# A change to a kernel

A Trainium2 kernel in raw Bass. Each change is traced through the code before it is run; then its result is given, and at the end why.

## The inputs

The reference program's inputs, by name, type and shape:

~~~text
x: float32 [8, 256, 1024]
itok_B_2_6: int32 [8]
itok_B_1_7: int32 [8]
L0_cond_W_gate: float32 [2752, 1024]
L0_cond_W_up: float32 [2752, 1024]
L0_cond_W_down: float32 [1024, 2752]
L0_cond_A_gate: float32 [1, 16, 16, 1024]
L0_cond_B_gate: float32 [1, 16, 2752, 16]
L0_cond_A_up: float32 [1, 16, 16, 1024]
L0_cond_B_up: float32 [1, 16, 2752, 16]
L0_cond_A_down: float32 [1, 16, 16, 2752]
L0_cond_B_down: float32 [1, 16, 1024, 16]
L1_cond_weight: float32 [1024, 1024]
L1_cond_bias: float32 [1024]
L1_cond_lora_a_weights: float32 [8, 16, 1024]
L1_cond_lora_b_weights: float32 [8, 1024, 16]
L1_cond_scaling_factors: float32 [8]
~~~

## The kernel

This version passes the check below. Parts that the changes do not touch are left out, as marked.

~~~python
from contextlib import ExitStack
import concourse.bass as bass
from concourse import mybir
F32 = mybir.dt.float32
F32R = mybir.dt.float32r
ACT = mybir.ActivationFunctionType
ALU = mybir.AluOpType
P = 128
Q = 32
# ... lines 10 to 15 stand in the diff
        self.before, self.body, self.turns = before, body, turns
        self.total = before + turns * body + after
    def at(self, h, s, n):
        if s is BEFORE:
            return h * self.total + n
        if s is AFTER:
            return h * self.total + (self.before + self.turns * self.body + n)
        return h * self.total + s * self.body + (self.before + n)
def build(nc, x, l0_index, l1_index, w_gate, w_up, w_down, a_gate, b_gate, a_up, b_up, a_down, b_down,
          w_out, bias_in, a_out, b_out, scale_in, out):
    NB, NS, H = x.shape
    F = w_gate.shape[0]
    R = a_gate.shape[2]
    HALVES = 2
    BH = NB // HALVES
    T = BH * NS
    TT = 512
    NT = T // TT
    KT = H // P
    HQ = H // NQ
    FB = 256
    TURNS = F // FB - 1
    MR = F % FB // NQ * NQ // 2
    QR = MR // Q
    ADDS = KT + 1
    assert (NS, TT, 2 * R, F % FB, F // FB) == (256, 2 * NS, Q, 2 * MR, 10) and MR == 96
    assert l0_index.shape[0] == NB and NT == 2 and KT == 8
    tokens = x.rearrange("b s h -> (b s) h")
    out_tokens = out.rearrange("b s h -> (b s) h")
    with ExitStack() as ctx:
        def sbuf(name, shape, dtype=F32):
            return ctx.enter_context(nc.sbuf_tensor(name, shape, dtype))
        def sem(name):
            return ctx.enter_context(nc.semaphore(name))
        X = sbuf("X", [P, 2, KT, T], F32R)
        acc = sbuf("acc", [P, ADDS, T])
        act = sbuf("act", [P, 2, 2, T], F32R)
        Wd = sbuf("Wd", [P, 2, 2, KT, P], F32R)
        Wk = [sbuf(f"Wk{j}", [P, 2, KT, P], F32R) for j in range(2)]
        raw = [sbuf(f"raw{j}", [P, 1024]) for j in range(RAW)]
# ... lines 56 to 62 stand in the diff
        stage = [sbuf(f"stage{j}", [P, 16, 64]) for j in range(2)]
        bias = sbuf("bias", [P, KT])
# ... lines 65 to 68 left out
        ps = [ctx.enter_context(nc.psum_tensor(f"ps{j}", [P, T], F32)) for j in range(4)]
        raw_full = [sem(f"raw_full{j}") for j in range(RAW)]
        turned_full = [sem(f"turned_full{j}") for j in range(TURNED)]
        hi_full = [sem(f"hi_full{j}") for j in range(TURNED)]
        lo_full = [sem(f"lo_full{j}") for j in range(TURNED)]
        wk_used = [[sem(f"wk_used{j}{g}") for g in range(2)] for j in range(2)]
        ad_loaded, ad_turned, ad_hi, ad_full = (sem(n) for n in ("ad_loaded", "ad_turned", "ad_hi", "ad_full"))
        unit_done = [[sem(f"unit_done{w}{c}") for c in range(2)] for w in range(2)]
        silu_done = [sem(f"silu_done{c}") for c in range(2)]
        mult_done = [sem(f"mult_done{c}") for c in range(2)]
        act_hi = [sem(f"act_hi{c}") for c in range(2)]
        act_full = [sem(f"act_full{c}") for c in range(2)]
# ... lines 81 to 111 stand in the diff
            return 2 + i % 2
# ... lines 113 to 122 stand in the diff
                    return [sp.value_load(flat[:, bass.ds(h * BH + b, 1)], min_val=0, max_val=rows - 1)
                            for b in range(BH)]
                l0 = indices(l0_index, a_gate.shape[1])
                l1 = indices(l1_index, a_out.shape[0])
                def slot(s, n):
# ... lines 128 to 141 stand in the diff
                def load_rows(s, n, w, group, step, nq):
                    buf, full = slot(s, n)
# ... lines 144 to 160 left out
                def load_b_pair(s, n, b_all, index, p):
                    buf, full = slot(s, n)
                    for b in range(2):
                        src = b_all[bass.ds(index[2 * p + b], 1), :, :].rearrange("o (i j) r -> (o i) (j r)", i=Q)
                        for m in range(2):
                            sp.dma_start(buf[0:Q, b * 512 + m * 256:b * 512 + (m + 1) * 256],
# ... lines 167 to 188 stand in the diff
                    load_rows(s, 4, w_up, (b + 1) * (FB // Q), 2, nq)
                    load_b(s, 5, b_up, (b + 1) * FB, 2 * nq)
# ... lines 191 to 205 stand in the diff
                load_b(BEFORE, 13, b_up, 0, 8)
                load_rows(BEFORE, 14, w_gate, 1, 2, NQ)
# ... lines 208 to 210 left out
                load_turn(AFTER, TURNS, QR)
                load_down(AFTER, 8, 0, (BLOCKS - 1) * FB, QR)
# ... lines 213 to 220 stand in the diff
                    factor = scale_in.rearrange("(n o) -> n o", o=1)[bass.ds(l1[b], 1), :]
                    sp.dma_start(buf[0:Q, b:b + 1], factor.to_broadcast([Q, 1]),
                                 allow_slow_non_contiguous=True).then_inc(full, 16)
# ... lines 224 to 228 left out
        def places(item, g, j, m, k_out=0):
            src, ks = turned[j], slice(4 * g, 4 * g + 4)
            if item in ("G", "U", "O"):
                wk = Wk[{"G": 0, "U": 1, "O": k_out % 2}[item]]
                return (src[:, 0:KT * m].rearrange("p (k m) -> p k m", k=KT)[:, ks, :],
                        [wk[:, 0, ks, 0:m]], wk[:, 1, ks, 0:m])
            if item in ("Agu0", "Agu1", "Al"):
                wk = Wk[0 if item == "Agu0" else 1][:, 0, ks, :].rearrange("p k (w l r) -> p k w l r", w=2, l=2)
                return (src[:, 0:512].rearrange("p (k w r) -> p k w r", k=KT, w=2)[:, ks, :, :],
                        [wk[:, :, :, 0, :]], wk[:, :, :, 1, :])
            if item in ("D0", "D1"):
                e = int(item[1])
                hi_lo = [Wd[0:m, g, l, :, e * 64:(e + 1) * 64].rearrange("p k (q i) -> p q k i", q=2)
                         for l in range(2)]
                return (src[0:m, g * 512:(g + 1) * 512].rearrange("p (q k i) -> p q k i", q=2, k=KT),
                        [hi_lo[0]], hi_lo[1])
            if item in ("Bg", "Bu"):
                w, nq = "gu".index(item[1]), m // Q
                rows = [Bf[r * Q:(r + 1) * Q, w, g, :, 0:m].rearrange("p w (q i) -> p w q i", q=nq)
# ... lines 248 to 253 stand in the diff
            home = Wk[0][:, p] if item[1] == "d" else Wd[:, 0, p]
            rows = [home[r * Q:(r + 1) * Q, ks, :].rearrange("p k (q i) -> p q k i", q=NQ) for r in range(3)]
            return (src[0:Q, :].rearrange("p (q k i) -> p q k i", q=NQ, k=KT)[:, :, ks, :], rows[0:2], rows[2])
# ... lines 257 to 288 stand in the diff
                        for home in homes:
# ... lines 290 to 306 stand in the diff
                def t_high(w, n):
                    eng.wait_ge(t_masked, h * T_CHAINS + n + 1)
                    nc.scalar.activation(Tm[w][0:Q, :], work[w][0:Q, :], ACT.Copy)
                    nc.scalar.activation(Tm[w][2 * Q:3 * Q, :], work[w][0:Q, :], ACT.Copy).then_inc(t_hi, 1)
                def turn(s, b, m):
# ... lines 312 to 320 left out
                    hi(s, 5, "Bu", b + 1, m)
# ... lines 322 to 345 stand in the diff
                act_high(0, BLOCKS - 1)
# ... lines 347 to 352 left out
                act_high(1, BLOCKS - 1)
# ... lines 354 to 368 stand in the diff
                hi(AFTER, 17, "Bl1")
# ... lines 370 to 376 stand in the diff
                            eng.dma_start(rows.rearrange("(t i) m -> i t m", i=Q),
                                          stage[m][q * Q:(q + 1) * Q, :, :]).then_inc(out_stored[m], 16)
                for k in range(KT):
                    if k + 2 < KT:
                        hi(AFTER, 18 + k, "O", k + 2)
                    if k % 2 and k > 1:
# ... lines 383 to 391 stand in the diff
            eng.affine_select(out=parity[:, :, 0], in_=parity[:, :, 0], compare_op=ALU.is_ge, fill=0.0,
                              base=R - 1, pattern=[[0, 2]], channel_multiplier=-1).then_inc(pick_set, 1)
            eng.affine_select(out=parity[:, :, 1], in_=parity[:, :, 1], compare_op=ALU.is_ge, fill=0.0,
                              base=-R, pattern=[[0, 2]], channel_multiplier=1).then_inc(pick_set, 1)
            eng.wait_ge(pick_set, 3)
            nc.gpsimd.tensor_scalar(pick_half[:, :], pick[:, :], 0.5, None, ALU.mult).then_inc(pick_ready, 1)
            with eng.Fori(0, HALVES) as h:
                def lo(s, n, item, at=0, m=P):
                    j, before = turned_at(h, s, n)
                    across = item[0] == "B"
# ... lines 402 to 408 stand in the diff
                        if item == "scale":
                            nc.gpsimd.tensor_tensor(home, homes[0], pick[:, 2 * g:2 * g + 2],
                                                    ALU.mult).then_inc(lo_full[j], 1)
                        else:
                            nc.gpsimd.tensor_tensor(home, src, homes[0].bitcast(F32),
                                                    ALU.subtract).then_inc(lo_full[j], 1)
                        if across:
                            item_full(eng, h, s, n, granules=g + 1)
                def ad_low(b, m):
# ... lines 418 to 439 stand in the diff
                lo(AFTER, 8, "D0", m=MR)
# ... lines 441 to 443 left out
                lo(AFTER, 11, "Bd1")
# ... lines 445 to 451 stand in the diff
                lo(AFTER, 17, "Bl1")
                for k in range(2, KT):
# ... lines 454 to 474 stand in the diff
                            src[0:nq * Q, :].rearrange("p (g c i) -> p c g i", g=16, c=2))
# ... lines 476 to 482 left out
                    elif item == "scale":
                        last = nc.vector.tensor_copy(dst[0:Q, 0:BH], src[0:Q, 0:BH])
                    else:
                        last = nc.vector.transpose(
# ... lines 487 to 502 stand in the diff
                    eng.wait_ge(act_hi[c], h * BLOCKS + b + 1)
                    nc.vector.tensor_tensor(act[:, c, 1, :], work[c][:, :], act[:, c, 0, :].bitcast(F32),
                                            ALU.subtract).then_inc(act_full[c], 1)
                def t_sum(src, w, n, factors):
# ... lines 507 to 512 left out
                    last.then_inc(t_masked, 1)
                def t_low(w, n):
                    eng.wait_ge(t_hi, h * T_CHAINS + n + 1)
                    nc.vector.tensor_tensor(Tm[w][Q:2 * Q, :], work[w][0:Q, :], Tm[w][0:Q, :].bitcast(F32),
                                            ALU.subtract).then_inc(t_full, 1)
# ... lines 518 to 524 stand in the diff
                def turn(s, b, nq):
# ... lines 526 to 534 left out
                    turn_item(s, 5, "Bu", nq)
# ... lines 536 to 569 stand in the diff
                turn(AFTER, TURNS, QR)
# ... lines 571 to 579 left out
                turn_item(AFTER, AL, "Al")
# ... lines 581 to 589 stand in the diff
                    add_down(b, i)
# ... lines 591 to 597 left out
                eng.wait_ge(bias_loaded, NQ * 16)
# ... lines 599 to 618 stand in the diff
                def tok(p):
                    return slice(p * TT, (p + 1) * TT)
# ... lines 621 to 628 left out
                def over_width(dst, j, m, item, stop=False):
                    for k in range(KT):
# ... lines 631 to 637 stand in the diff
                            last.then_inc(wk_used[j][k // 4], 1)
# ... lines 639 to 642 left out
                def units(c, b, m, items, b_items):
# ... lines 644 to 652 stand in the diff
                        eng.wait_ge(t_full, h * T_CHAINS + w + 1)
                        adapter(dst, lambda p: Bf[:, w, c, p, 0:m], Tm[w]).then_inc(unit_done[w][c], 1)
                def down_tile(b, i, m, stop=True):
# ... lines 656 to 666 left out
                                         stop=(stop and c == 1))
# ... lines 668 to 675 stand in the diff
                    units(1, b, P, [(s, -2), (s, -1)], [(s, -5), (s, -3)])
                    units(0, b + 1, m, [(s, 2), (s, 4)], [(s, 3), (s, 5)])
                    down_operands(s, b, 0)
# ... lines 679 to 700 stand in the diff
                b = BLOCKS - 1
# ... lines 702 to 719 stand in the diff
                            eng.wait_ge(t_full, h * T_CHAINS + 3)
                            item_full(eng, h, AFTER, 10)
# ... lines 722 to 731 stand in the diff
                                          X[:, l, k, tok(p)], start=(k == 0 and l == 0),
                                          stop=(k == KT - 1 and l == 1))
                    if k % 4 == 3:
                        last.then_inc(wk_used[1][k // 4], 1)
# ... lines 736 to 746 stand in the diff
                            eng.wait_ge(t_full, h * T_CHAINS + 4)
                            item_full(eng, h, AFTER, 16)
                            item_full(eng, h, AFTER, 17)
                        adapter(ps[(k - 2) % 4], lambda p: Wd[0:3 * Q, 0, p, k - 2, :], Tm[0]
                                ).then_inc(out_done, 1)
# ... lines 752 to 773 left out
~~~

## The check

Each version is built for the chip and then run in the instruction-level simulator with its race detector on. The run must end, and the outputs must be finite and agree with the reference within bounds. A version can fail by a data race, a semaphore race, a deadlock, NaN or inf, wrong values, a read of memory that it has not written, or a refusal by the build. The simulator fills memory that was never written with NaN and refuses most reads of bytes that still belong to an earlier tile. The race detector takes semaphore waits and drains, with what follows from them, as order. Queue order serves between TensorE's matmuls and transposes, except in the row-tile case below; on another engine it does not order a compute instruction's write after an earlier compute instruction's read, whatever the distance. It also counts as data races, when nothing orders them, two engines on one PSUM bank and 32-partition quadrant, reads included; two matmuls from different row tiles of one tiling mode into one bank and quadrant; and two Pool instructions in which different Q7 cores both read or both write the same 16 partitions, the cores being counted from each operand's start partition. A wait on an engine's compute instruction covers its earlier compute instructions. Most reads of SBUF or PSUM bytes last written under another tensor's name are refused, padding included.

## Change 1, to the kernel above

~~~diff
--- before.py
+++ after.py
@@ -10,6 +10,7 @@
 NQ = P // Q
 RAW = 4
 TURNED = 2
+START = 1
 BEFORE, AFTER = "before", "after"
 class Tally:
     def __init__(self, before, body, after, turns):
@@ -56,7 +57,7 @@
         turned = [sbuf(f"turned{j}", [P, 1024]) for j in range(TURNED)]
         work = [sbuf(f"work{j}", [P, T]) for j in range(2)]
         Bf = sbuf("Bf", [96, 2, 2, 2, P], F32R)
-        Ad_raw = sbuf("Ad_raw", [P, 2, 64])
+        Ad_raw = sbuf("Ad_raw", [2 * Q, FB])
         Ad_turned = sbuf("Ad_turned", [P, 2, 2, Q])
         Ad = sbuf("Ad", [P, 2, 2, 2, Q], F32R)
         Tm = [sbuf(f"Tm{j}", [96, T], F32R) for j in range(2)]
@@ -81,31 +82,31 @@
         t_copied, t_summed, t_masked, t_hi, t_full = (sem(n) for n in (
             "t_copied", "t_summed", "t_masked", "t_hi", "t_full"))
         down_done, down_added = sem("down_done"), sem("down_added")
-        acc_zeroed, x_turned, x_hi, x_full = (sem(n) for n in ("acc_zeroed", "x_turned", "x_hi", "x_full"))
+        acc_set, x1_hi, x1_full = sem("acc_set"), sem("x1_hi"), sem("x1_full")
         out_done, out_added, out_turned = (sem(n) for n in ("out_done", "out_added", "out_turned"))
         out_stored = [sem(f"out_stored{m}") for m in range(2)]
         bias_loaded, pick_set, pick_ready = (sem(n) for n in ("bias_loaded", "pick_set", "pick_ready"))
         BLOCKS = TURNS + 2
-        RAW_BEFORE, TURN_ITEMS, RAW_AFTER = 16, 8, 24
+        ITEMS_BEFORE, TURN_ITEMS, ITEMS_AFTER = 16, 8, 24
         X_PIECES = 8
-        A_DMAS, DMAS = 4 * NQ, 4
-        AL, LAST = 12, 8
-        raw_dmas = {BEFORE: [A_DMAS] * NT + [DMAS] * (RAW_BEFORE - NT), "turn": [DMAS] * TURN_ITEMS,
-                    AFTER: [DMAS] * AL + [A_DMAS] + [DMAS] * (RAW_AFTER - AL - 1)}
+        AGU = [0, 5]
+        X_AT = [1, 2, 3, 4, 6, 7, 8, 9]
+        AL = 12
+        DMAS = 4
+        FIRST_ITEMS = ["Agu0", "x0", "x1", "x2", "x3", "Agu1", "x4", "x5", "x6", "x7", "G", "Bg", "U", "Bu"]
         WK_USED = [1 + 2 * BLOCKS + KT // 2, 1 + 2 * BLOCKS + 1 + KT // 2]
         DOWNS = BLOCKS * ADDS
         T_CHAINS = 4
-        def raw_loaded(h, s, n):
-            j = n % RAW
-            per = {part: sum(d[j::RAW]) * 16 for part, d in raw_dmas.items()}
-            part = s if isinstance(s, str) else "turn"
-            return Tally(per[BEFORE], per["turn"], per[AFTER], TURNS).at(h, s, sum(raw_dmas[part][j:n + 1:RAW]) * 16)
+        def in_ring(ring, h, s, n):
+            return n % ring, Tally(ITEMS_BEFORE // ring, TURN_ITEMS // ring, ITEMS_AFTER // ring, TURNS).at(
+                h, s, n // ring)
         def turned_at(h, s, n):
-            t = TURN_ITEMS // TURNED
-            return n % TURNED, Tally(t, t, RAW_AFTER // TURNED, TURNS).at(h, s, n // TURNED)
+            return in_ring(TURNED, h, s, n)
+        def by_vector(n, item):
+            return item[0] == "x" and n % 2 == 0
         def item_full(eng, h, s, n, granules=2):
             j, before = turned_at(h, s, n)
-            eng.wait_ge(lo_full[j], before * 2 + granules)
+            eng.wait_ge(lo_full[j], START + before * 2 + granules)
         def down_pair(b, i):
             if isinstance(b, int) and b == BLOCKS - 1:
                 return 2 if i == 0 else (2 + i) % 4
@@ -113,10 +114,6 @@
         block = ctx.enter_context(nc.Block())
         @block.sync
         def _(sp):
-            for q in range(NQ):
-                sp.dma_start(bias[q * Q:(q + 1) * Q, :],
-                             bias_in.rearrange("(q k i) -> q i k", q=NQ, k=KT)[q],
-                             allow_slow_non_contiguous=True).then_inc(bias_loaded, 16)
             with sp.Fori(0, HALVES) as h:
                 def indices(table, rows):
                     flat = table.rearrange("(o n) -> o n", o=1)
@@ -128,14 +125,10 @@
                     last = n - RAW
                     if s is BEFORE and last < 0:
                         for j in range(TURNED):
-                            sp.wait_ge(turned_full[j], turned_at(h, BEFORE, 0)[1])
-                    elif s is BEFORE and NT <= last < NT + X_PIECES:
-                        sp.wait_ge(x_turned, h * X_PIECES + (last - NT + 1))
+                            sp.wait_ge(turned_full[j], START + turned_at(h, BEFORE, 0)[1])
                     else:
-                        if s is BEFORE and last >= NT:
-                            last -= X_PIECES
                         j, before = turned_at(h, s, last)
-                        sp.wait_ge(turned_full[j], before + 1)
+                        sp.wait_ge(turned_full[j], START + before + 1)
                     return raw[n % RAW], raw_full[n % RAW]
                 def quadrants(nq):
                     return [(q, 0, 8) for q in range(nq)] if nq == 4 else [(0, 0, 8), (1, 0, 8), (2, 0, 4), (2, 4, 8)]
@@ -167,22 +160,19 @@
                                          src[:, m * 256:(m + 1) * 256]).then_inc(full, 16)
                 def load_a(s, n, parts):
                     buf, full = slot(s, n)
-                    for a_all, index, g, col in parts:
-                        for c in range(NQ):
-                            src = a_all[bass.ds(index, 1), :, c * HQ:(c + 1) * HQ].rearrange("o r m -> (o r) m")
-                            sp.dma_start(buf[c * Q + g * R:c * Q + (g + 1) * R, col:col + HQ], src
-                                         ).then_inc(full, 16)
+                    for g, (a_all, index) in enumerate(parts):
+                        sp.dma_start(buf[g * R:(g + 1) * R, :],
+                                     a_all[bass.ds(index, 1), :, :].rearrange("o r m -> (o r) m")
+                                     ).then_inc(full, 16)
                 def load_ad(f0, nq):
                     for b in range(BH):
-                        for q, lo, hi in quadrants(nq):
-                            src = a_down[0, bass.ds(l0[b], 1), :, bass.ds(f0 + q * 64 + 8 * lo, 8 * (hi - lo))]
-                            at = q * Q + b % 2 * R
-                            sp.dma_start(Ad_raw[at:at + R, b // 2, 8 * lo:8 * hi],
-                                         src.rearrange("o r m -> (o r) m")).then_inc(ad_loaded, 16)
+                        src = a_down[0, bass.ds(l0[b], 1), :, bass.ds(f0, nq * 64)]
+                        sp.dma_start(Ad_raw[b * R:(b + 1) * R, 0:nq * 64],
+                                     src.rearrange("o r m -> (o r) m")).then_inc(ad_loaded, 16)
                 def load_turn(s, b, nq):
                     load_down(s, 0, 0, b * FB, NQ)
                     load_down(s, 1, 1, b * FB, NQ)
-                    sp.wait_ge(ad_turned, h * BLOCKS + b)
+                    sp.wait_ge(ad_turned, START + h * BLOCKS + b)
                     load_ad(b * FB, NQ)
                     load_rows(s, 2, w_gate, (b + 1) * (FB // Q), 2, nq)
                     load_b(s, 3, b_gate, (b + 1) * FB, 2 * nq)
@@ -191,15 +181,15 @@
                     load_rows(s, 6, w_gate, (b + 1) * (FB // Q) + 1, 2, nq)
                     load_rows(s, 7, w_up, (b + 1) * (FB // Q) + 1, 2, nq)
                 for p in range(NT):
-                    load_a(BEFORE, p, [(a, l0[2 * p + b], b, w * HQ)
-                                       for w, a in enumerate((a_gate[0], a_up[0])) for b in range(2)])
-                for n in range(X_PIECES):
-                    first_col, first_token = n // 4 * 128, n % 4 * 256
-                    buf, full = slot(BEFORE, NT + n)
-                    for c in range(NQ):
-                        src = tokens[bass.ds(h * T + first_token, 256), c * HQ + first_col:c * HQ + first_col + 128]
-                        sp.dma_start(buf[c * Q:(c + 1) * Q, :].rearrange("i (t m) -> i t m", t=8),
-                                     src.rearrange("(t i) m -> i t m", i=Q)).then_inc(full, 16)
+                    load_a(BEFORE, AGU[p], [(a, l0[2 * p + b]) for a in (a_gate[0], a_up[0]) for b in range(2)])
+                    for n in range(4 * p, 4 * p + 4):
+                        first_col, first_token = n // 4 * 128, n % 4 * 256
+                        buf, full = slot(BEFORE, X_AT[n])
+                        for c in range(NQ):
+                            col = c * HQ + first_col
+                            src = tokens[bass.ds(h * T + first_token, 256), col:col + 128]
+                            sp.dma_start(buf[c * Q:(c + 1) * Q, :].rearrange("i (t m) -> i t m", t=8),
+                                         src.rearrange("(t i) m -> i t m", i=Q)).then_inc(full, 16)
                 load_rows(BEFORE, 10, w_gate, 0, 2, NQ)
                 load_b(BEFORE, 11, b_gate, 0, 8)
                 load_rows(BEFORE, 12, w_up, 0, 2, NQ)
@@ -213,8 +203,8 @@
                 load_down(AFTER, 9, 1, (BLOCKS - 1) * FB, QR)
                 load_b_pair(AFTER, 10, b_down[0], l0, 0)
                 load_b_pair(AFTER, 11, b_down[0], l0, 1)
-                load_a(AFTER, AL, [(a_out, l1[b], b % 2, b // 2 * HQ) for b in range(BH)])
-                sp.wait_ge(ad_turned, h * BLOCKS + (BLOCKS - 1))
+                load_a(AFTER, AL, [(a_out, l1[b]) for b in range(BH)])
+                sp.wait_ge(ad_turned, START + h * BLOCKS + (BLOCKS - 1))
                 buf, full = slot(AFTER, 13)
                 load_ad((BLOCKS - 1) * FB, QR)
                 for b in range(BH):
@@ -248,6 +238,11 @@
                         for r in range(3)]
                 return (src[0:Q, 0:2 * FB].rearrange("p (w q c i) -> p w q c i", w=2, q=NQ, c=2)[:, :, 0:nq, g, :],
                         rows[0:2], rows[2])
+            if item[0] == "x":
+                n = int(item[1])
+                ks, ts = slice(n // 4 * 4 + 2 * g, n // 4 * 4 + 2 * g + 2), slice(n % 4 * 256, n % 4 * 256 + 256)
+                return (src[:, :].rearrange("p (k t) -> p k t", k=4)[:, 2 * g:2 * g + 2, :],
+                        [X[:, 0, ks, ts]], X[:, 1, ks, ts])
             if item == "scale":
                 return src[0:Q, 2 * g:2 * g + 2], [scale_row[:, 2 * g:2 * g + 2]], pick_scale[:, 2 * g:2 * g + 2]
             p = int(item[2])
@@ -257,32 +252,37 @@
         @block.scalar
         def _(act_eng):
             eng = act_eng
+            for sem_ in (*silu_done, *out_stored):
+                eng.sem_inc(sem_, START)
             with eng.Fori(0, HALVES) as h:
                 def home_free(item, g, n):
                     if item in ("Agu0", "Agu1"):
-                        eng.wait_ge(out_done, h * KT)
+                        p = int(item[3])
+                        eng.wait_ge(wk_used[p][g], START + h * WK_USED[p])
+                    elif item[0] == "x":
+                        eng.wait_ge(wk_used[1][int(item[1]) // 4], START + h * WK_USED[1])
                     elif item == "G":
-                        eng.wait_ge(wk_used[0][g], h * WK_USED[0] + n + 1)
+                        eng.wait_ge(wk_used[0][g], START + h * WK_USED[0] + n + 1)
                     elif item == "U":
-                        eng.wait_ge(wk_used[1][g], h * WK_USED[1] + n + 1)
+                        eng.wait_ge(wk_used[1][g], START + h * WK_USED[1] + n + 1)
                     elif item in ("Bg", "Bu"):
-                        eng.wait_ge(unit_done["gu".index(item[1])][g], h * BLOCKS + n)
+                        eng.wait_ge(unit_done["gu".index(item[1])][g], START + h * BLOCKS + n)
                     elif item in ("D0", "D1"):
-                        eng.wait_ge(down_done, h * DOWNS + n * ADDS)
-                        eng.wait_ge(out_done, h * KT)
+                        eng.wait_ge(down_done, START + h * DOWNS + n * ADDS)
+                        eng.wait_ge(out_done, START + h * KT)
                     elif item in ("Bd0", "Bd1"):
                         for gg in range(2):
-                            eng.wait_ge(wk_used[0][gg], h * WK_USED[0] + (1 + 2 * BLOCKS))
+                            eng.wait_ge(wk_used[0][gg], START + h * WK_USED[0] + (1 + 2 * BLOCKS))
                     elif item == "Al":
-                        eng.wait_ge(wk_used[1][g], h * WK_USED[1] + (1 + 2 * BLOCKS))
+                        eng.wait_ge(wk_used[1][g], START + h * WK_USED[1] + (1 + 2 * BLOCKS))
                     elif item == "O":
-                        eng.wait_ge(wk_used[n % 2][g], h * WK_USED[n % 2] + (1 + n % 2 + 2 * BLOCKS + n // 2))
-                        eng.wait_ge(down_done, h * DOWNS + DOWNS)
+                        eng.wait_ge(wk_used[n % 2][g], START + h * WK_USED[n % 2] + (1 + n % 2 + 2 * BLOCKS + n // 2))
+                        eng.wait_ge(down_done, START + h * DOWNS + DOWNS)
                     elif item in ("Bl0", "Bl1"):
-                        eng.wait_ge(down_done, h * DOWNS + DOWNS)
+                        eng.wait_ge(down_done, START + h * DOWNS + DOWNS)
                 def hi(s, n, item, at=0, m=P):
                     j, before = turned_at(h, s, n)
-                    eng.wait_ge(turned_full[j], before + 1)
+                    eng.wait_ge(turned_full[j], START + before + 1)
                     for g in range(2):
                         home_free(item, g, at)
                         src, homes, _ = places(item, g, j, m, at)
@@ -290,17 +290,17 @@
                             last = nc.scalar.activation(home, src, ACT.Copy)
                         last.then_inc(hi_full[j], 1)
                 def silu(c, b):
-                    eng.wait_ge(unit_done[0][c], h * BLOCKS + b + 1)
-                    eng.wait_ge(act_full[c], h * BLOCKS + b)
+                    eng.wait_ge(unit_done[0][c], START + h * BLOCKS + b + 1)
+                    eng.wait_ge(act_full[c], START + h * BLOCKS + b)
                     eng.wait_ge(t_full, h * T_CHAINS + (c + 1))
                     nc.scalar.activation(work[c][:, :], ps[2 * c][:, :], ACT.Silu).then_inc(silu_done[c], 1)
                 def act_high(c, b):
-                    eng.wait_ge(mult_done[c], h * BLOCKS + b + 1)
-                    eng.wait_ge(down_done, h * DOWNS + b * ADDS)
+                    eng.wait_ge(mult_done[c], START + h * BLOCKS + b + 1)
+                    eng.wait_ge(down_done, START + h * DOWNS + b * ADDS)
                     nc.scalar.activation(act[:, c, 0, :], work[c][:, :], ACT.Copy).then_inc(act_hi[c], 1)
                 def ad_high(b, m):
-                    eng.wait_ge(ad_turned, h * BLOCKS + b + 1)
-                    eng.wait_ge(down_done, h * DOWNS + b * ADDS)
+                    eng.wait_ge(ad_turned, START + h * BLOCKS + b + 1)
+                    eng.wait_ge(down_done, START + h * DOWNS + b * ADDS)
                     nc.scalar.activation(Ad[0:m, :, :, 0, :], Ad_turned[0:m, :, :, :], ACT.Copy).then_inc(ad_hi, 1)
                 def t_copy(src, w):
                     nc.scalar.activation(work[w][0:Q, :], src, ACT.Copy).then_inc(t_copied, 1)
@@ -322,24 +322,16 @@
                     silu(0, b + 1)
                     hi(s, 6, "G", 2 * b + 3, m)
                     hi(s, 7, "U", 2 * b + 3, m)
-                hi(BEFORE, 0, "Agu0")
-                hi(BEFORE, 1, "Agu1")
-                for n in range(X_PIECES):
-                    ks, ts = slice(n // 4 * 4, n // 4 * 4 + 4), slice(n % 4 * 256, n % 4 * 256 + 256)
-                    eng.wait_ge(x_turned, h * X_PIECES + n + 1)
-                    nc.scalar.activation(X[:, 0, ks, ts], acc[:, ks, ts], ACT.Copy).then_inc(x_hi, 1)
-                hi(BEFORE, 2, "G", 0)
-                hi(BEFORE, 3, "Bg", 0)
-                hi(BEFORE, 4, "U", 0)
-                hi(BEFORE, 5, "Bu", 0)
-                eng.wait_ge(wk_used[1][1], h * WK_USED[1] + 1)
+                for n, item in enumerate(FIRST_ITEMS):
+                    hi(BEFORE, n, item)
+                eng.wait_ge(wk_used[1][1], START + h * WK_USED[1] + 1)
                 t_copy(ps[2][Q:2 * Q, :], 0)
                 t_copy(ps[2][3 * Q:4 * Q, :], 1)
                 t_high(0, 0)
                 t_high(1, 1)
                 silu(0, 0)
-                hi(BEFORE, 6, "G", 1)
-                hi(BEFORE, 7, "U", 1)
+                hi(BEFORE, 14, "G", 1)
+                hi(BEFORE, 15, "U", 1)
                 with eng.Fori(0, TURNS) as s:
                     turn(s, s, P)
                 turn(AFTER, TURNS, MR)
@@ -354,15 +346,15 @@
                 hi(AFTER, AL, "Al")
                 hi(AFTER, 13, "scale")
                 last_block = h * DOWNS + (BLOCKS - 1) * ADDS
-                eng.wait_ge(down_added, last_block + 1)
-                eng.wait_ge(act_full[1], h * BLOCKS + BLOCKS)
+                eng.wait_ge(down_added, START + last_block + 1)
+                eng.wait_ge(act_full[1], START + h * BLOCKS + BLOCKS)
                 t_copy(acc[Q:2 * Q, KT, :], 1)
                 t_high(1, 2)
                 for k in range(KT):
-                    eng.wait_ge(down_added, last_block + 2 + k)
-                    nc.scalar.activation(X[:, 0, k, :], acc[:, k, :], ACT.Copy).then_inc(x_hi, 1)
+                    eng.wait_ge(down_added, START + last_block + 2 + k)
+                    nc.scalar.activation(X[:, 0, k, :], acc[:, k, :], ACT.Copy).then_inc(x1_hi, 1)
                 hi(AFTER, 14, "O", 0)
-                eng.wait_ge(wk_used[1][1], h * WK_USED[1] + (2 + 2 * BLOCKS))
+                eng.wait_ge(wk_used[1][1], START + h * WK_USED[1] + (2 + 2 * BLOCKS))
                 t_copy(ps[3][Q:2 * Q, :], 0)
                 hi(AFTER, 15, "O", 1)
                 hi(AFTER, 16, "Bl0")
@@ -370,7 +362,7 @@
                 t_high(0, 3)
                 def store(pair):
                     for m in range(2):
-                        eng.wait_ge(out_turned, h * KT + (2 * pair + m + 1))
+                        eng.wait_ge(out_turned, START + h * KT + (2 * pair + m + 1))
                         for q in range(NQ):
                             col = q * HQ + pair * 2 * Q
                             rows = out_tokens[bass.ds(h * T + m * TT, TT), col:col + 2 * Q]
@@ -383,9 +375,15 @@
                         store((k - 3) // 2)
                 store(KT // 2 - 1)
             for m in range(2):
-                eng.wait_ge(out_stored[m], HALVES * (KT // 2) * NQ * 16)
+                eng.wait_ge(out_stored[m], START + HALVES * (KT // 2) * NQ * 16)
         @block.gpsimd
         def _(eng):
+            for sem_ in (*lo_full, ad_full):
+                eng.sem_inc(sem_, START)
+            for q in range(NQ):
+                eng.dma_start(bias[q * Q:(q + 1) * Q, :],
+                              bias_in.rearrange("(q k i) -> q i k", q=NQ, k=KT)[q],
+                              allow_slow_non_contiguous=True).then_inc(bias_loaded, 16)
             eng.memset(pick[:, :], 1.0).then_inc(pick_set, 1)
             eng.wait_ge(pick_set, 1)
             parity = pick[:, :].rearrange("p (w b) -> p w b", b=2)
@@ -402,7 +400,7 @@
                     if across:
                         item_full(eng, h, s, n - 1)
                         if item == "Bd0":
-                            eng.wait_ge(ad_full, h * BLOCKS + BLOCKS)
+                            eng.wait_ge(ad_full, START + h * BLOCKS + BLOCKS)
                     for g in range(2):
                         eng.wait_ge(hi_full[j], before * 2 + (g + 1))
                         src, homes, home = places(item, g, j, m, at)
@@ -418,22 +416,31 @@
                     eng.wait_ge(ad_hi, h * BLOCKS + b + 1)
                     nc.gpsimd.tensor_tensor(Ad[0:m, :, :, 1, :], Ad_turned[0:m, :, :, :],
                                             Ad[0:m, :, :, 0, :].bitcast(F32), ALU.subtract).then_inc(ad_full, 1)
-                def x_low(ks, ts, n):
-                    eng.wait_ge(x_hi, h * (X_PIECES + KT) + n + 1)
-                    nc.gpsimd.tensor_tensor(X[:, 1, ks, ts], acc[:, ks, ts], X[:, 0, ks, ts].bitcast(F32),
-                                            ALU.subtract).then_inc(x_full, 1)
+                def x1_low(k):
+                    eng.wait_ge(x1_hi, h * KT + k + 1)
+                    nc.gpsimd.tensor_tensor(X[:, 1, k, :], acc[:, k, :], X[:, 0, k, :].bitcast(F32),
+                                            ALU.subtract).then_inc(x1_full, 1)
+                def acc_start(ks):
+                    for k in ks:
+                        nc.gpsimd.tensor_tensor(acc[:, k, :], X[:, 0, k, :].bitcast(F32),
+                                                X[:, 1, k, :].bitcast(F32), ALU.add).then_inc(acc_set, 1)
                 def turn(s, b, m):
                     lo(s, 0, "D0")
                     lo(s, 1, "D1")
                     ad_low(b, P)
                     for n, item in enumerate(("G", "Bg", "U", "Bu", "G", "U")):
                         lo(s, 2 + n, item, m=m)
-                lo(BEFORE, 0, "Agu0")
-                lo(BEFORE, 1, "Agu1")
-                for n in range(X_PIECES):
-                    x_low(slice(n // 4 * 4, n // 4 * 4 + 4), slice(n % 4 * 256, n % 4 * 256 + 256), n)
-                for n, item in enumerate(("G", "Bg", "U", "Bu", "G", "U")):
-                    lo(BEFORE, 2 + n, item)
+                for n, item in enumerate(FIRST_ITEMS):
+                    if not by_vector(n, item):
+                        lo(BEFORE, n, item)
+                eng.wait_ge(out_turned, START + h * KT)
+                for n in X_AT[-2:]:
+                    item_full(eng, h, BEFORE, n)
+                acc_start(range(0, 4))
+                lo(BEFORE, 14, "G")
+                acc_start(range(4, 6))
+                lo(BEFORE, 15, "U")
+                acc_start(range(6, 8))
                 with eng.Fori(0, TURNS) as s:
                     turn(s, s, P)
                 turn(AFTER, TURNS, MR)
@@ -445,7 +452,7 @@
                 lo(AFTER, AL, "Al")
                 lo(AFTER, 13, "scale")
                 for k in range(KT):
-                    x_low(k, slice(0, T), X_PIECES + k)
+                    x1_low(k)
                 lo(AFTER, 14, "O", 0)
                 lo(AFTER, 15, "O", 1)
                 lo(AFTER, 16, "Bl0")
@@ -454,21 +461,30 @@
                     lo(AFTER, 16 + k, "O", k)
         @block.vector
         def _(eng):
+            for sem_ in (*turned_full, ad_turned, *act_full, *mult_done, down_added, out_turned, out_added):
+                eng.sem_inc(sem_, START)
             with eng.Fori(0, HALVES) as h:
                 def turn_item(s, n, item, nq=NQ):
-                    raw_n = n + X_PIECES if s is BEFORE and n >= NT else n
                     j, before = turned_at(h, s, n)
-                    eng.wait_ge(raw_full[raw_n % RAW], raw_loaded(h, s, raw_n))
-                    eng.wait_ge(lo_full[j], before * 2)
-                    src, dst = raw[raw_n % RAW], turned[j]
+                    jr, loaded = in_ring(RAW, h, s, n)
+                    eng.wait_ge(raw_full[jr], (loaded + 1) * (DMAS * 16))
+                    eng.wait_ge(lo_full[j], START + before * 2)
+                    src, dst = raw[jr], turned[j]
                     if item in ("G", "U", "O"):
                         last = nc.vector.transpose(
                             dst[:, 0:KT * nq * Q].rearrange("p (k q i) -> p k q i", k=KT, q=nq),
                             src[:, 0:nq * HQ].rearrange("p (q k i) -> p k q i", q=nq, k=KT))
                     elif item in ("Agu0", "Agu1", "Al"):
-                        last = nc.vector.transpose(
-                            dst[:, 0:512].rearrange("p (k w i) -> p k w i", k=KT, w=2),
-                            src[:, 0:512].rearrange("p (w k i) -> p k w i", w=2, k=KT))
+                        for w in range(2):
+                            for q in range(NQ):
+                                last = nc.vector.transpose(
+                                    dst[q * Q:(q + 1) * Q, 0:512].rearrange(
+                                        "p (k w i) -> p k w i", k=KT, w=2)[:, :, w, :],
+                                    src[w * Q:(w + 1) * Q, q * HQ:(q + 1) * HQ].rearrange(
+                                        "p (k i) -> p k i", k=KT))
+                    elif item[0] == "x":
+                        last = nc.vector.transpose(dst[:, :].rearrange("p (k t i) -> p k t i", k=4, t=8),
+                                                   src[:, :].rearrange("p (t k i) -> p k t i", t=8, k=4))
                     elif item in ("D0", "D1"):
                         last = nc.vector.transpose(
                             dst[0:nq * Q, :].rearrange("p (c g i) -> p c g i", c=2, g=16),
@@ -487,16 +503,25 @@
                             dst[0:Q, :].rearrange("p (i j) -> p j i", j=Q),
                             src[0:Q, :].rearrange("p (b j r) -> p j b r", b=2, r=R))
                     last.then_inc(turned_full[j], 1)
+                def item_low(n, item):
+                    j, before = turned_at(h, BEFORE, n)
+                    for g in range(2):
+                        eng.wait_ge(hi_full[j], before * 2 + (g + 1))
+                        src, homes, home = places(item, g, j, P)
+                        nc.vector.tensor_tensor(home, src, homes[0].bitcast(F32), ALU.subtract
+                                                ).then_inc(lo_full[j], 1)
                 def turn_ad(b, nq):
-                    m = nq * Q
-                    eng.wait_ge(ad_loaded, (h * BLOCKS + b + 1) * BH * DMAS * 16)
-                    eng.wait_ge(ad_full, h * BLOCKS + b)
-                    nc.vector.transpose(Ad_turned[0:m, :, :, :],
-                                        Ad_raw[0:m, :, :].rearrange("p w (c i) -> p c w i", c=2)
-                                        ).then_inc(ad_turned, 1)
+                    eng.wait_ge(ad_loaded, (h * BLOCKS + b + 1) * BH * 16)
+                    eng.wait_ge(ad_full, START + h * BLOCKS + b)
+                    for w in range(NT):
+                        for q in range(nq):
+                            last = nc.vector.transpose(
+                                Ad_turned[q * Q:(q + 1) * Q, :, w, :],
+                                Ad_raw[w * Q:(w + 1) * Q, q * 64:(q + 1) * 64].rearrange("p (c i) -> p c i", c=2))
+                    last.then_inc(ad_turned, 1)
                 def multiply(c, b):
-                    eng.wait_ge(unit_done[1][c], h * BLOCKS + b + 1)
-                    eng.wait_ge(silu_done[c], h * BLOCKS + b + 1)
+                    eng.wait_ge(unit_done[1][c], START + h * BLOCKS + b + 1)
+                    eng.wait_ge(silu_done[c], START + h * BLOCKS + b + 1)
                     nc.vector.tensor_tensor(work[c][:, :], work[c][:, :], ps[2 * c + 1][:, :], ALU.mult
                                             ).then_inc(mult_done[c], 1)
                 def act_low(c, b):
@@ -518,7 +543,7 @@
                 def add_down(b, i):
                     base = h * DOWNS + b * ADDS
                     pair = down_pair(b, i)
-                    eng.wait_ge(down_done, base + i + 1)
+                    eng.wait_ge(down_done, START + base + i + 1)
                     dst = acc[0:2 * Q, KT, :] if i == 0 else acc[:, i - 1, :]
                     src = ps[pair][0:2 * Q, :] if i == 0 else ps[pair][:, :]
                     nc.vector.tensor_tensor(dst, dst, src, ALU.add).then_inc(down_added, 1)
@@ -536,34 +561,23 @@
                     turn_item(s, 6, "G", nq)
                     turn_item(s, 7, "U", nq)
                     multiply(0, b + 1)
-                    eng.wait_ge(down_added, h * DOWNS + b * ADDS)
+                    eng.wait_ge(down_added, START + h * DOWNS + b * ADDS)
+                    eng.wait_ge(acc_set, h * (KT + 1) + (KT + 1))
                     for i in range(ADDS):
                         add_down(b, i)
-                eng.wait_ge(out_turned, h * KT)
-                nc.vector.memset(acc[0:2 * Q, KT, :], 0.0).then_inc(acc_zeroed, 1)
-                turn_item(BEFORE, 0, "Agu0")
-                turn_item(BEFORE, 1, "Agu1")
-                for n in range(X_PIECES):
-                    raw_n = NT + n
-                    src = raw[raw_n % RAW]
-                    eng.wait_ge(raw_full[raw_n % RAW], raw_loaded(h, BEFORE, raw_n))
-                    ks, ts = slice(n // 4 * 4, n // 4 * 4 + 4), slice(n % 4 * 256, n % 4 * 256 + 256)
-                    nc.vector.transpose(acc[:, ks, ts].rearrange("p k (t i) -> p k t i", i=Q),
-                                        src[:, :].rearrange("p (t k i) -> p k t i", t=8, k=4)
-                                        ).then_inc(x_turned, 1)
-                turn_item(BEFORE, 2, "G")
-                turn_item(BEFORE, 3, "Bg")
-                turn_item(BEFORE, 4, "U")
-                turn_item(BEFORE, 5, "Bu")
+                eng.wait_ge(out_turned, START + h * KT)
+                nc.vector.memset(acc[0:2 * Q, KT, :], 0.0).then_inc(acc_set, 1)
+                for n, item in enumerate(FIRST_ITEMS):
+                    turn_item(BEFORE, n, item)
+                    if n and by_vector(n - 1, FIRST_ITEMS[n - 1]):
+                        item_low(n - 1, FIRST_ITEMS[n - 1])
                 eng.wait_ge(pick_ready, 1)
                 t_sum(ps[2][0:Q, :], 0, 0, pick_half)
                 t_sum(ps[2][2 * Q:3 * Q, :], 1, 1, pick_half)
                 t_low(0, 0)
                 t_low(1, 1)
-                turn_item(BEFORE, 6, "G")
-                turn_item(BEFORE, 7, "U")
-                eng.wait_ge(x_turned, h * X_PIECES + X_PIECES)
-                eng.wait_ge(acc_zeroed, h + 1)
+                turn_item(BEFORE, 14, "G")
+                turn_item(BEFORE, 15, "U")
                 multiply(0, 0)
                 with eng.Fori(0, TURNS) as s:
                     turn(s, s, NQ)
@@ -581,9 +595,9 @@
                 turn_item(AFTER, 13, "scale")
                 turn_item(AFTER, 14, "O")
                 turn_item(AFTER, 15, "O")
-                eng.wait_ge(down_added, h * DOWNS + b * ADDS)
+                eng.wait_ge(down_added, START + h * DOWNS + b * ADDS)
                 add_down(b, 0)
-                eng.wait_ge(down_added, h * DOWNS + (b * ADDS + 1))
+                eng.wait_ge(down_added, START + h * DOWNS + (b * ADDS + 1))
                 t_sum(acc[0:Q, KT, :], 1, 2, pick_half)
                 t_low(1, 2)
                 for i in range(1, ADDS):
@@ -599,20 +613,22 @@
                 for k in range(KT):
                     if k + 4 < KT:
                         turn_item(AFTER, 20 + k, "O")
-                    eng.wait_ge(out_done, h * KT + k + 1)
+                    eng.wait_ge(out_done, START + h * KT + k + 1)
                     nc.vector.scalar_tensor_tensor(out=acc[:, k, :], in0=ps[k % 4][:, :], scalar=bias[:, k:k + 1],
                                                    in1=acc[:, k, :], op0=ALU.add, op1=ALU.add
                                                    ).then_inc(out_added, 1)
                     if k % 2:
-                        eng.wait_ge(out_added, h * KT + k + 1)
+                        eng.wait_ge(out_added, START + h * KT + k + 1)
                         for m in range(2):
-                            eng.wait_ge(out_stored[m], h * (KT // 2 * NQ * 16) + k // 2 * (NQ * 16))
+                            eng.wait_ge(out_stored[m], START + h * (KT // 2 * NQ * 16) + k // 2 * (NQ * 16))
                             nc.vector.transpose(
                                 stage[m][:, :, :].rearrange("p t (k i) -> p t k i", k=2),
                                 acc[:, k - 1:k + 1, m * TT:(m + 1) * TT].rearrange("p k (t i) -> p t k i", i=Q)
                             ).then_inc(out_turned, 1)
         @block.tensor
         def _(eng):
+            for sem_ in (*wk_used[0], *wk_used[1], *unit_done[0], *unit_done[1], down_done, out_done):
+                eng.sem_inc(sem_, START)
             with eng.Fori(0, HALVES) as h:
                 def matmul(dst, stationary, moving, start=False, stop=False):
                     return nc.tensor.matmul(dst, stationary, moving, start=start, stop=stop)
@@ -631,7 +647,7 @@
                         if k % 4 == 0:
                             item_full(eng, h, *item, granules=k // 4 + 1)
                         if item[0] is AFTER and item[1] >= AL:
-                            eng.wait_ge(x_full, h * (X_PIECES + KT) + (X_PIECES + k + 1))
+                            eng.wait_ge(x1_full, h * KT + (k + 1))
                         last = three(dst, Wk[j][:, 0, k, 0:m], Wk[j][:, 1, k, 0:m],
                                      [X[:, 0, k, :], X[:, 1, k, :]], start=(k == 0), stop=(stop and k == KT - 1))
                         if k % 4 == 3:
@@ -644,9 +660,9 @@
                     for w in range(2):
                         dst = ps[2 * c + w][0:m, :]
                         if c == 0:
-                            eng.wait_ge(silu_done[0] if w == 0 else mult_done[0], h * BLOCKS + b)
+                            eng.wait_ge(silu_done[0] if w == 0 else mult_done[0], START + h * BLOCKS + b)
                         else:
-                            eng.wait_ge(down_added, h * DOWNS + b * ADDS)
+                            eng.wait_ge(down_added, START + h * DOWNS + b * ADDS)
                             eng.wait_ge(t_summed, h * T_CHAINS + 2)
                         over_width(dst, w, m, items[w])
                         item_full(eng, h, *b_items[w], granules=c + 1)
@@ -668,8 +684,8 @@
                     return last
                 def down_operands(s, b, first):
                     for c in range(2):
-                        eng.wait_ge(act_full[c], h * BLOCKS + b + 1)
-                    eng.wait_ge(ad_full, h * BLOCKS + b + 1)
+                        eng.wait_ge(act_full[c], START + h * BLOCKS + b + 1)
+                    eng.wait_ge(ad_full, START + h * BLOCKS + b + 1)
                     item_full(eng, h, s, first)
                     item_full(eng, h, s, first + 1)
                 def turn(s, b, m):
@@ -679,22 +695,22 @@
                     base = h * DOWNS + b * ADDS
                     for i in range(ADDS):
                         if i < 2:
-                            eng.wait_ge((silu_done, mult_done)[i][1], h * BLOCKS + b + 1)
+                            eng.wait_ge((silu_done, mult_done)[i][1], START + h * BLOCKS + b + 1)
                         else:
-                            eng.wait_ge(down_added, base + (i - 1))
+                            eng.wait_ge(down_added, START + base + (i - 1))
                         down_tile(b, i, P).then_inc(down_done, 1)
-                eng.wait_ge(out_added, h * KT)
-                for p in range(NT):
-                    for k in range(KT):
-                        if k % 4 == 0:
-                            item_full(eng, h, BEFORE, p, granules=k // 4 + 1)
-                            eng.wait_ge(x_full, h * (X_PIECES + KT) + (k + 4))
-                        for l in range(2):
-                            last = matmul(ps[2][:, tok(p)], Wk[p][:, 0, k, :], X[:, l, k, tok(p)],
-                                          start=(k == 0 and l == 0), stop=(k == KT - 1 and l == 1))
-                        if k % 4 == 3:
-                            last.then_inc(wk_used[p][k // 4], 1)
-                units(0, 0, P, [(BEFORE, 2), (BEFORE, 4)], [(BEFORE, 3), (BEFORE, 5)])
+                eng.wait_ge(out_added, START + h * KT)
+                for kq in range(2):
+                    for p in range(NT):
+                        item_full(eng, h, BEFORE, AGU[p], granules=kq + 1)
+                        for n in X_AT[4 * kq + 2 * p:4 * kq + 2 * p + 2]:
+                            item_full(eng, h, BEFORE, n)
+                        for k in range(4 * kq, 4 * kq + 4):
+                            for l in range(2):
+                                last = matmul(ps[2][:, tok(p)], Wk[p][:, 0, k, :], X[:, l, k, tok(p)],
+                                              start=(k == 0 and l == 0), stop=(k == KT - 1 and l == 1))
+                        last.then_inc(wk_used[p][kq], 1)
+                units(0, 0, P, [(BEFORE, 10), (BEFORE, 12)], [(BEFORE, 11), (BEFORE, 13)])
                 with eng.Fori(0, TURNS) as s:
                     turn(s, s, P)
                 turn(AFTER, TURNS, MR)
@@ -702,18 +718,18 @@
                 units(1, b, MR, [(AFTER, 6), (AFTER, 7)], [(AFTER, 3), (AFTER, 5)])
                 down_operands(AFTER, b, 8)
                 base = h * DOWNS + b * ADDS
-                eng.wait_ge(silu_done[1], h * BLOCKS + BLOCKS)
+                eng.wait_ge(silu_done[1], START + h * BLOCKS + BLOCKS)
                 down_tile(b, 0, MR).then_inc(down_done, 1)
                 for k in range(KT + 2):
                     if k < KT:
                         if k == 0:
-                            eng.wait_ge(mult_done[1], h * BLOCKS + BLOCKS)
+                            eng.wait_ge(mult_done[1], START + h * BLOCKS + BLOCKS)
                         elif k == 1:
-                            eng.wait_ge(silu_done[0], h * BLOCKS + BLOCKS)
+                            eng.wait_ge(silu_done[0], START + h * BLOCKS + BLOCKS)
                         elif k == 2:
-                            eng.wait_ge(mult_done[0], h * BLOCKS + BLOCKS)
+                            eng.wait_ge(mult_done[0], START + h * BLOCKS + BLOCKS)
                         else:
-                            eng.wait_ge(down_added, base + (k - 2))
+                            eng.wait_ge(down_added, START + base + (k - 2))
                         down_tile(b, k + 1, MR, stop=False)
                     if k >= 2:
                         if k == 2:
@@ -722,10 +738,10 @@
                             item_full(eng, h, AFTER, 11)
                         adapter(ps[down_pair(b, k - 1)], lambda p: Wk[0][0:3 * Q, p, k - 2, :], Tm[1]
                                 ).then_inc(down_done, 1)
-                eng.wait_ge(down_added, base + 6)
+                eng.wait_ge(down_added, START + base + 6)
                 item_full(eng, h, AFTER, AL)
                 for k in range(KT):
-                    eng.wait_ge(x_full, h * (X_PIECES + KT) + (X_PIECES + k + 1))
+                    eng.wait_ge(x1_full, h * KT + (k + 1))
                     for p in range(NT):
                         for l in range(2):
                             last = matmul(ps[3][0:2 * Q, tok(p)], Wk[1][:, 0, k, p * 2 * Q:(p + 1) * 2 * Q],
@@ -736,11 +752,11 @@
                 for k in range(KT + 2):
                     if k < KT:
                         if k < 3:
-                            eng.wait_ge(down_added, base + (7 + k))
+                            eng.wait_ge(down_added, START + base + (7 + k))
                         elif k == 3:
                             eng.wait_ge(t_summed, h * T_CHAINS + 4)
                         else:
-                            eng.wait_ge(out_added, h * KT + (k - 3))
+                            eng.wait_ge(out_added, START + h * KT + (k - 3))
                         over_width(ps[k % 4], k % 2, P, (AFTER, 14 + k + (2 if k >= 2 else 0)))
                     if k >= 2:
                         if k == 2:
~~~

### Trace

1. Hunks in order.
- Constants: adds START = 1.
- Buffers: Ad_raw becomes [64, 256].
- Semaphores: acc_zeroed, x_turned, x_hi and x_full go; acc_set, x1_hi and x1_full come. AGU, X_AT, FIRST_ITEMS, in_ring and by_vector are new.
- Sync: bias loads leave; slot waits change; load_a, load_ad and the x loads are rewritten.
- places: gains "x".
- Scalar: sem_inc on silu_done and out_stored; home_free for Agu and x; one FIRST_ITEMS loop.
- Pool: sem_inc on lo_full and ad_full; bias DMAs; x1_low; acc_start.
- Vector: sem_inc on seven groups; x items through turned; item_low; split transposes; acc_set wait.
- Tensor: sem_inc on four groups; the first adapter product runs kq outside p, on ps[2].

2. START. Raised semaphores are silu_done, out_stored, lo_full, ad_full, turned_full, ad_turned, act_full, mult_done, down_added, out_turned, out_added, wk_used, unit_done, down_done and out_done. Does a printed wait on one of them lack START? SP: turned_full twice, ad_turned twice, all with it. Scalar: home_free, hi, silu, act_high, ad_high, down_added, store and the last out_stored wait, all with it. Pool: out_turned and item_full, with it; its hi_full, ad_hi and x1_hi waits are on unraised ones and carry none. Vector and Tensor waits on t_full, t_summed, t_hi, act_hi, x1_full, ad_loaded and raw_full rightly carry none. The left-out lines cannot be checked.

3. out_stored mixes a `sem_inc` of 1 with DMA increments of 16. The Trainium skill's DMA page says such a semaphore should be 0 at first DMA use and be waited on in multiples of 16. Can a wait pass early? The first vector wait is >= 1, met only by the sem_inc, since stores follow out_turned, which follows that wait. The next is >= 1 + 64, the sum of one pair's four DMAs for that m, with no later pair in flight. The last is 1 + 2*4*4*16 = 513, all of them. The arithmetic is exact; whether a check objects to the odd base is a remaining risk, not a shown failure.

4. Raw ring. The wait is now `(loaded + 1) * (DMAS * 16)`, so every item needs four DMAs. Agu: two arrays times two b, 4. x: four c, 4. Al: BH = T/256 = 4. Scale: 4. b_pair: 2*2. Row, B and down items had DMAS = 4 in the old table. BEFORE 16, turn 8 and AFTER 24 all divide by RAW = 4. For n = 4, SP waits for item 0 turned; for n = 0 at h = 1, for both rings at START + 56 − one ring holds 8 + 9*4 + 12 = 56 per half. Counts agree.

5. load_a writes `buf[g * R:(g + 1) * R, :]`, g = 2w + b, so partitions 0 to 63 are full 1024-column rows. Vector reads `src[w * Q:(w + 1) * Q, q * HQ:(q + 1) * HQ]` as (k i), 8*32 = 256 = HQ, into quadrant q at [k, w, i]. The old layout put the same 16 rows in quadrant c at column w*HQ, so the result is identical. For Al, g = b gives w = b//2 and half b%2, as before. Nothing outside the 64 partitions is read.

6. Ad. Ad_raw row b*16, columns 0:nq*64; the transpose reads [w*32.., q*64..] as (c i) into Ad_turned[q*32.., :, w, :]. With nq = 3 columns 0:192 are loaded and read. ad_loaded steps 4*16 per block, matching `BH * 16`. SP reloads after START + h*11 + b on ad_turned, incremented on the last of the eight (or six) transposes; a wait on it covers earlier ones. Ad_turned is rewritten after ad_full, which follows ad_hi.

7. SBUF: X 65536, acc 36864, act 16384, Wd 16384, Wk 16384, raw 16384, turned 8192, work 8192, Bf 4096, Ad_raw 1024, Ad_turned 512, Ad 1024, Tm 8192, stage 8192, bias 32: 207392 bytes. The growth is 512 bytes, and the usable space is about 208 KiB. The left-out pick tensors look small by their slices, so this is not tight.

8. x items. The transpose gives (k t i), 4*8*32 = 1024. places takes k rows 2g and 2g+1 of 256 tokens into X[:, 0, ks, ts], with ks = n//4*4 + 2g. SP loaded col c*HQ + n//4*128, tokens n%4*256, so values land as the old acc tiles did. Shapes [128, 2, 256] match on all operands, all starting at partition 0.

9. lo_full[0] now has two incrementers: is that a semaphore race? Even x items are n = 2, 4, 6, 8, by Vector; 0, 10 and 12 by Pool. Vector's turn_item(2) waits lo_full[0] >= 1 + 2, so Pool's two are in. item_low(2) waits hi_full[0] >= 3 and 4 and raises to 5. turn_item(4) waits 5; so on to 11 after n = 8. turn_item(10) waits 1 + 10; Pool's lo(10) needs hi_full 11, which follows turned_full from that turn. The sequence is one chain, so each value has one source.

10. Deadlock trip. Vector turns 0, 1, then 2 (needs Pool's 0), 3 (needs Pool's 1), item_low(2), 4, 5 (needs Pool's 3), item_low(4), 6, 7 (needs Pool's 5), item_low(6), 8, 9, item_low(8), 10. Scalar hi goes 0..13 in the same order. hi(10, "G") waits wk_used[0][0] >= 2, from Tensor at kq = 0, p = 0, needing items 0, 1, 2. U needs p = 1: items 5, 3, 4; kq = 1 needs 6 to 9. All precede 10. Pool's 14 needs wk_used of units(0, 0), fed by 10 to 13 and t_low, and Vector runs t_low before turn 14. No cycle.

11. Tensor. ps[2] is 4 KiB per partition; tok(0) and tok(1) are separate 2 KiB banks. Interleaving the two open groups is therefore safe under the Trainium skill's PSUM page: first_mm clears only its own bank. start falls at kq = 0, stop at kq = 1, one wk_used increment per (p, kq). Scalar's t_copy waits wk_used[1][1] after kq = 1, p = 1, the last matmul.

12. X reuse at h = 1. hi waits wk_used[1][n//4] >= START + WK_USED[1]; the 28th increment belongs to O at k = 7, whose half g reads X k 4g..4g+3, the final readers. Pool's x1_low reads precede x1_full, which Tensor waits on. Wk[0] ends with O at k = 6, likewise counted. Closed.

13. acc. acc_start reads X after item_full for 8 and 9: lo_full[0] covers Vector's four, lo_full[1] Pool's own, and both imply the hi copies. It writes acc after out_turned START + h*8, the previous half's last reads (4 pairs times 2). Vector's first add_down waits `acc_set` h*9 + 9: eight from Pool and one memset. Only the full sum is awaited, and the next half's increments come after these waits. Later, Scalar rewrites X after down_added, hence after acc_set, so acc_start's reads are covered. hi + lo keeps the value nearly in full precision.

14. Pool neighbours: acc_start and x operands all start at partition 0, so cores map alike; Bg and Bu still wait item_full(n−1) before and themselves after. Bias: four DMAs, wait NQ*16, now from Pool; plain copies.

15. Weighing: no failing access, count or cycle was found. The riskiest new access is acc_start against add_down, closed by the acc_set wait of 9 per half. The residual doubts are out_stored's odd base and left-out waits. The forecast is a pass.

Verdict before the run: it passes the check (chance of passing: 77 in 100).

### Result

The version passed the check.

## Why change 1 passed

A near version deadlocked:

~~~text
DeadlockException: Deadlock detected!
simulate(): machine quiescent with 41 timeline(s) still parked — deadlock:
  core 0 I-1086: parked on SemWait { wait: SyncWait { sync_type: semaphore, id: 115, ant_name: Some("ad_turned"), wait_mode: sem_ge_reg, wait_value: None, wait_reg: Some("Activation_tmp_1048") }, receive_overhead_ns: 4 }
  core 0 I-1855: parked on SemWait { wait: SyncWait { sync_type: semaphore, id: 116, ant_name: Some("ad_hi"), wait_mode: sem_ge_reg, wait_value: None, wait_reg: Some("Pool_tmp_1852") }, receive_overhead_ns: 35 }
[cut]
~~~

From that version to this one:

~~~diff
--- before.py
+++ after.py
@@ -512,5 +512,5 @@
                                                 ).then_inc(lo_full[j], 1)
                 def turn_ad(b, nq):
-                    eng.wait_ge(ad_loaded, (h * BLOCKS + b + 1) * BH * DMAS * 16)
+                    eng.wait_ge(ad_loaded, (h * BLOCKS + b + 1) * BH * 16)
                     eng.wait_ge(ad_full, START + h * BLOCKS + b)
                     for w in range(NT):
~~~

The `Ad` path could break most easily. `load_ad` used to issue `DMAS` = 4 DMAs for each of `BH` = 4 batches, so each block added 16 * 16 = 256 to `ad_loaded`. It now issues one per batch: 4 * 16 = 64. `eng.wait_ge(ad_loaded, (h * BLOCKS + b + 1) * BH * 16)` asks for exactly 64 more per block, and SP's next `load_ad` waits for `ad_turned`, so no later block can fill the count early.

The near version kept `BH * DMAS * 16`. At h = 0, b = 0 it asks for 256 where only 64 can arrive. SP sends the next 64 only after `sp.wait_ge(ad_turned, START + h * BLOCKS + b)` passes with b = 1, and the transposes that would raise `ad_turned` stand behind the unmet wait.

The message names the consequences. I-1086, on an Activation register, is parked on `ad_turned`, which fits `ad_high`. I-1855, on a Pool register, is parked on `ad_hi`, which fits `ad_low`. The Vector wait itself is not in the printed part, so block 0 is the likely place by the code's counts. The deciding rule comes from the code: a wait must not exceed the increments that can precede it. On a chip this would hang as well (not run).

The trace in hindsight. Step 6 decided it: "ad_loaded steps 4*16 per block, matching `BH * 16`", the very line on which the near version deadlocked. Steps 9, 10, 12 and 13 close the other new chains, and their counts (11 on `lo_full[0]`, 28 on `wk_used[1]`, 9 on `acc_set` per half) recount. Step 2's list leaves out Pool's `ad_full` wait before `Bd0`, which carries START as printed. Steps 2 and 7 rested partly on left-out lines. The pass settles, for the checker, step 3's doubt about the odd base of `out_stored` and step 2's about unprinted waits; on the chip the odd base stays open (not run).

To carry over. When a load is regrouped into fewer DMAs, recount the increments per trip against every wait on that semaphore. Then check whether the loader itself waits for the consumer, since then a threshold left at the old count can never be reached.
